# A change to a kernel

A Trainium2 kernel in raw Bass. Each change is traced through the code before it is run; then its result is given, and at the end why.

## The inputs

From the reference program:

~~~python
kernel_name = 'mk_adj_preln_d2_adj_r2_3d5ef0'
~~~

The reference program's inputs, by name, type and shape:

~~~text
x: float32 [3327, 256]
adj: float32 [3327, 3327]
L0_gnn_W_sa: float32 [256, 256]
L0_gnn_a_sa: float32 [1, 512]
L0_gnn_W_gcnb: float32 [256, 256]
L0_gnn_b_gcnb: float32 [256]
L0_gnn_Wa: float32 [1, 512]
L0_gnn_ba: float32 [1]
L0_gnn_Wb: float32 [1, 512]
L0_gnn_bb: float32 [1]
L1_gnn_W_stack: float32 [2, 256, 512]
~~~

## The kernel

This version passes the check below. Parts that the changes do not touch are left out, as marked.

~~~python
from contextlib import ExitStack
import concourse.bass as bass
from concourse import mybir
F32 = mybir.dt.float32
F32R = mybir.dt.float32r
U8 = mybir.dt.uint8
ALU = mybir.AluOpType
ACT = mybir.ActivationFunctionType
AX = mybir.AxisListType.X
P = 128
N = 3327
T = (N + P - 1) // P
NP = T * P
D = 256
K = D // P
PAIRS = T // 2
LAYERS = 2
SLOPE = 0.01
EPS_LN = 1e-5
EPS_DEN = 1e-5
GX = D + 2
HX = D + 4
WC = GX + HX + 2
UNITS = T // 2
HALF_U = 7
C = 512
CHUNKS = (N + C - 1) // C
WIDTH = [C] * (CHUNKS - 1) + [NP - C * (CHUNKS - 1)]
REAL = [C] * (CHUNKS - 1) + [N - C * (CHUNKS - 1)]
BODY = 2 * CHUNKS
LEAD = 14
def ring(slots, last=()):
    def build(steps):
        whole = (steps - len(last)) if last else steps
        return [i % slots for i in range(whole)] + list(last)
    return build
def before(slots, i):
    n = len(slots)
    j = i - 1
    while slots[j % n] != slots[i]:
        j -= 1
    return j
STAGE = ring(6, [3])(UNITS)
WORK1 = ring(5)(UNITS)
HALF1 = ring(3, [1])(UNITS)
SBANK = ring(5)(BODY)
TBANK = ring(2)(BODY)
WORK2 = ring(5)(BODY)
HALF2 = ring(3)(BODY)
def two_graph_blocks(nc, xt, adjt, wx, rows, wst, out):
    ctx = ExitStack()
    with ctx:
        def sb(name, shape, dt):
            return ctx.enter_context(nc.sbuf_tensor(name, shape, dt))
        def sem(name):
            return ctx.enter_context(nc.semaphore(name))
        adj8_d = nc.dram_tensor("adj8_scratch", [T, P, NP], U8).ap()
        whT_d = nc.dram_tensor("whT_scratch", [T, P, 2 * K * P], F32).ap()
        x1_d = nc.dram_tensor("x1_scratch", [T, P, D], F32).ap()
        X = sb("X", [P, T, D], F32)
        RA = sb("RA", [P, T, 516], F32R)
        RB = sb("RB", [P, T * 516], F32R)
        G = RB[:, :].rearrange("p (t c) -> p t c", t=T)
        WsT = RB[:, 0:2 * K * NP].rearrange("p (s k n) -> p s k n", s=2, k=K)
        ROW = sb("ROW", [P, 2, NP], F32)
        SLB = ROW[:, 0, :]
        STG = ROW[:, 1, 0:6 * C].rearrange("p (s c) -> p s c", s=6)
        WRAW0 = ROW[:, 1, 0:2 * WC].rearrange("p (k c) -> p k c", k=K)
        AROW = ROW[:, 1, 2 * WC:2 * WC + 2 * D]
        WRAW1 = ROW[:, 0, 0:K * 2 * D].rearrange("p (k c) -> p k c", k=K)
        AF = sb("AF", [P, 5, C], F32)
        HN = AF[:, 0, :].rearrange("p (h c) -> p h c", h=2)
        FR = sb("FR", [P, 9, C], F32R)
        AH, AL, RR = 0, 3, 6
        HT = [FR[:, 2 * b:2 * b + 2, :].rearrange("p s (k n) -> p s k n", k=K) for b in range(2)]
        WHS = FR[:, 4:6, :].rearrange("p h (s d n) -> p h s d n", s=2, d=K)
        WSL = FR[:, 8, :].rearrange("p (s k c) -> p s k c", s=2, k=K)
        A8 = sb("A8", [P, 2, NP], U8)
        WX = sb("WX", [P, 2, K, WC], F32R)
        PEB = sb("PEB", [P, 2, GX], F32)
        PAB = sb("PAB", [P, 2, GX], F32)
        BIAS = sb("BIAS", [P, GX], F32)
        IDN = sb("IDN", [P, P], F32)
        MV = sb("MV", [P, T, 2], F32)
        BN = sb("BN", [P, 2, 6], F32)
        LNT = sb("LNT", [P, 6, T], F32)
        RSTD, NMR = LNT[:, 4, :], LNT[:, 5, :]
        XA = sb("XA", [P, T, 2], F32)
        SR = sb("SR", [P, T], F32)
        COL = sb("COL", [P, 48], F32)
        WV = COL[:, 0:4].rearrange("p (s k) -> p s k", s=2)
        ZZ = COL[:, 4:8].rearrange("p (h c) -> p h c", h=2)
        SG = COL[:, 8:12].rearrange("p (h c) -> p h c", h=2)
        DN = COL[:, 12:14]
        CA = COL[:, 14:16]
        MX = COL[:, 16:16 + CHUNKS]
        SM = COL[:, 24:40].rearrange("p (h c) -> p h c", h=2)
        NMX = COL[:, 40:42]
        DEN = COL[:, 42:43]
        RIN = COL[:, 43:44]
        AG = COL[:, 44:48].rearrange("p (h c) -> p h c", h=2)
        PS = ctx.enter_context(nc.psum_tensor("PS", [P, 8, C], F32))
        x_in = [sem(f"x_in{i}") for i in range(2)]
        w_in = sem("w_in")
        const_in = sem("const_in")
        ident0 = sem("ident0")
        ident = sem("ident")
# ... lines 108 to 111 left out
        w_ready = sem("w_ready")
# ... lines 113 to 123 left out
        h2_mm = sem("h2_mm")
        slb_done = sem("slb_done")
        ghi_done = sem("ghi_done")
        glo_done = sem("glo_done")
        h2hi_done = sem("h2hi_done")
        h2lo_done = sem("h2lo_done")
        stage_full = [sem(f"stage_full{i}") for i in range(6)]
        s_done = sem("s_done")
        u8_done = sem("u8_done")
        lr_done = sem("lr_done")
        e_done = sem("e_done")
        masked = sem("masked")
        adjr_done = sem("adjr_done")
        hi_done = sem("hi_done")
        lo_done = sem("lo_done")
        mm_done = sem("mm_done")
        first_done = sem("first_done")
        e_copied = sem("e_copied")
        a_copied = sem("a_copied")
# ... lines 143 to 149 left out
        adj8_stored = [sem(f"adj8_stored{i}") for i in range(2)]
# ... lines 151 to 183 left out
        o_read = sem("o_read")
        res_done = sem("res_done")
        x1_back = [sem(f"x1_back{i}") for i in range(2)]
        out_ready = sem("out_ready")
        out_stored = sem("out_stored")
        block = ctx.enter_context(nc.Block())
        stage_uses = [STAGE.count(s) for s in range(6)]
        def staged(pr, u):
            return pr * (16 * stage_uses[STAGE[u]]) + 16 * (STAGE[:u].count(STAGE[u]) + 1)
        @block.sync
        def _(sp):
            sp.sem_inc(whT_stored, 16)
            sp.dma_start(BIAS[:, :], rows[:, 2 * D:2 * D + GX]).then_inc(const_in, 16)
            sp.dma_start(AROW, rows[:, 0:2 * D]).then_inc(w_in, 16)
            sp.dma_start(WRAW0[:, :, 0:GX + D + 2], wx).then_inc(w_in, 16)
            half = 14
            sp.dma_start(X[:, 0:half, :], xt[:, 0:half, :]).then_inc(x_in[0], 16)
            sp.dma_start(X[:, half:T, :], xt[:, half:T, :]).then_inc(x_in[1], 16)
            sp.wait_ge(w_ready, 2)
            with sp.Fori(0, PAIRS) as pr:
                for u in range(UNITS):
                    b = before(STAGE, u)
                    sp.wait_ge(adjr_done, pr * UNITS + (LEAD + b + 1))
                    sp.wait_ge(masked, pr * UNITS + (LEAD + b + 1))
                    reached = sp.to_reg(pr * UNITS + (LEAD + b + 1))
                    sp.wait_ge(w_ready, 2)
                    sp.wait_ge(u8_done, reached)
                    sp.dma_start(STG[:, STAGE[u], :],
                                 adjt[bass.ds(pr, 1), :, 2 * u:2 * u + 2, :].rearrange("o p j i -> p (o j i)"))\
                      .then_inc(stage_full[STAGE[u]], 16)
            sp.wait_ge(s_done, PAIRS * UNITS)
            for i in range(2):
                sp.wait_ge(adj8_stored[i], 16 * PAIRS + 16)
            with sp.Fori(0, LAYERS) as layer:
                reached = sp.to_reg(layer * (PAIRS * BODY) + (LEAD - CHUNKS))
                sp.wait_ge(w_ready, 2)
                sp.wait_ge(t_done, reached)
                sp.dma_start(WRAW1, wst[bass.ds(layer, 1), :, :, :].rearrange("o p k c -> p (o k) c"))\
                  .then_inc(w1_in, 16)
                with sp.Fori(0, PAIRS) as pr:
                    reached = sp.to_reg(layer * PAIRS + pr + (1 + LEAD))
                    sp.wait_ge(w_ready, 2)
                    sp.wait_ge(wtlo_done, reached)
                    sp.dma_start(whT_d[bass.ds(2 * pr, 2), :, :].rearrange("t p f -> p t f"),
                                 FR[:, 4:6, :].bitcast(F32)).then_inc(whT_stored, 16)
                reached = sp.to_reg(layer * (16 * PAIRS) + (16 * PAIRS + 16))
                sp.wait_ge(w_ready, 2)
                sp.wait_ge(whT_stored, reached)
                with sp.Fori(0, PAIRS) as pr:
                    for h in range(2):
                        reached = sp.to_reg(layer * (PAIRS * BODY) + pr * BODY + (LEAD + CHUNKS * (h - 1)))
                        sp.wait_ge(w_ready, 2)
                        sp.wait_ge(sc_done, reached)
                        sp.dma_start(FR[:, RR + h, :].bitcast(F32),
                                     whT_d[bass.ds(2 * pr + h, 1), :, :].rearrange("o p f -> p (o f)"))\
                          .then_inc(whT_full[h], 16)
                        reached = sp.to_reg(layer * (PAIRS * BODY) + pr * BODY + (LEAD + CHUNKS * (h - 1)))
                        sp.wait_ge(w_ready, 2)
                        sp.wait_ge(m_done, reached)
                        sp.dma_start(A8[:, h, :],
                                     adj8_d[bass.ds(2 * pr + h, 1), :, :].rearrange("o p f -> p (o f)"))\
                          .then_inc(adj8_full[h], 16)
            sp.wait_ge(t_done, LEAD + LAYERS * PAIRS * BODY)
            back = ROW[:, :, :].rearrange("p h (t d) -> p (h t) d", d=D)
            for i, (t0, t1) in enumerate(((0, PAIRS), (PAIRS, T))):
# ... lines 249 to 256 left out
              .then_inc(out_stored, 16)
            sp.dma_start(out[full * P:N, :], X[0:N - full * P, full, :]).then_inc(out_stored, 16)
            sp.wait_ge(out_stored, 48)
            sp.wait_ge(x1_stored, 16 * PAIRS)
        @block.gpsimd
        def _(pool):
            pool.sem_inc(u8_done, LEAD)
            pool.sem_inc(alo_done, LEAD)
            nc.gpsimd.memset(IDN[:, :], 0.0).then_inc(ident0, 1)
            nc.gpsimd.memset(RA[:, :, D:D + 1].bitcast(F32), 1.0).then_inc(ones_set, 1)
            nc.gpsimd.memset(RA[:, :, D + 1:D + 2].bitcast(F32), 0.0).then_inc(ones_set, 1)
            pool.wait_ge(ident0, 1)
            nc.gpsimd.affine_select(out=IDN[:, :], in_=IDN[:, :], compare_op=ALU.not_equal, fill=1.0,
                                    base=0, pattern=[[-1, P]], channel_multiplier=1).then_inc(ident, 1)
            pool.wait_ge(slb_done, PAIRS + LEAD)
            pool.wait_ge(h2lo_done, T + LEAD)
            pool.wait_ge(htlo_done, PAIRS)
            with pool.Fori(0, PAIRS) as pr:
                for u in range(UNITS):
                    s = WORK1[u]
                    reached = pool.to_reg(pr * UNITS + (LEAD + before(WORK1, u) + 1))
                    pool.wait_ge(ident, 1)
                    pool.wait_ge(lo_done, reached)
                    nc.gpsimd.tensor_tensor(
                        AF[:, s, :].rearrange("p (j i) -> p j i", j=2),
                        SLB[:, bass.ds(pr * 256, 256)].unsqueeze(1).broadcast_to([P, 2, 256]),
                        SR[:, 2 * u:2 * u + 2].unsqueeze(2).broadcast_to([P, 2, 256]),
                        ALU.add).then_inc(s_done, 1)
                    landed = pool.to_reg(staged(pr, u))
                    stored = pool.to_reg(pr * 16 + 16)
                    pool.wait_ge(ident, 1)
                    if u in (0, HALF_U):
                        pool.wait_ge(adj8_stored[u // HALF_U], stored)
                    pool.wait_ge(stage_full[STAGE[u]], landed)
                    nc.gpsimd.tensor_copy(
                        A8[:, :, 2 * u * P:2 * (u + 1) * P].rearrange("p h (j i) -> p j h i", j=2),
                        STG[:, STAGE[u], :].rearrange("p (j h i) -> p j h i", j=2, h=2)).then_inc(u8_done, 1)
            with pool.Fori(0, LAYERS) as layer:
                with pool.Fori(0, PAIRS) as pr:
                    pool.wait_ge(x_ready, layer * T + pr * 2 + 2)
                    pool.wait_ge(tp1_done, layer * PAIRS + pr + LEAD)
                    reached = pool.to_reg(layer * (PAIRS * BODY) + LEAD)
                    pool.wait_ge(ident, 1)
                    pool.wait_ge(av_done, reached)
                    nc.gpsimd.tensor_copy(HN, X[:, bass.ds(2 * pr, 2), :]).then_inc(hn1_done, 1)
                with pool.Fori(0, PAIRS) as pr:
                    for c in range(BODY):
                        w = WIDTH[c % CHUNKS]
                        pool.wait_ge(ahi_done, layer * (PAIRS * BODY) + pr * BODY + (c + 1))
                        nc.gpsimd.tensor_tensor(FR[:, AL + HALF2[c], 0:w], AF[:, WORK2[c], 0:w],
                                                FR[:, AH + HALF2[c], 0:w].bitcast(F32), ALU.subtract)\
                          .then_inc(alo_done, 1)
        @block.scalar
        def _(act):
            for s in (slb_done, adjr_done, e_copied):
                act.sem_inc(s, LEAD)
            for s in adj8_stored:
                act.sem_inc(s, 16)
            act.wait_ge(ln_in, 1)
            nc.scalar.activation(LNT[:, 1, :], LNT[:, 0, :], ACT.Sqrt).then_inc(ln_sqrt, 1)
            def normalise(pr):
                act.wait_ge(tp_done, pr + LEAD)
                for h in range(2):
                    last = nc.scalar.activation(HN[:, h, :], X[:, bass.ds(2 * pr + h, 1), :].squeeze(1),
                                                ACT.Relu, scale=RSTD[:, bass.ds(2 * pr + h, 1)],
                                                bias=NMR[:, bass.ds(2 * pr + h, 1)])
                last.then_inc(hn_done, 1)
            def transposed_high(pr, b):
                act.wait_ge(tp_done, pr + 1 + LEAD)
                if not isinstance(pr, int):
                    act.wait_ge(h2_mm, pr * 2 - 2 + LEAD)
                nc.scalar.activation(HT[b][:, 0, :, :], PS[:, 4, :].rearrange("p (k n) -> p k n", k=K),
                                     ACT.Copy).then_inc(hthi_done, 1)
            def outputs_high(pr):
                act.wait_ge(sl_mm, pr + 1)
                nc.scalar.activation(SLB[:, bass.ds(pr * 256, 256)], PS[:, 5, 0:256], ACT.Copy)\
                  .then_inc(slb_done, 1)
                for h in range(2):
                    act.wait_ge(g_mm, pr * 2 + (h + 1))
                    nc.scalar.activation(G[:, bass.ds(2 * pr + h, 1), 0:GX].squeeze(1),
                                         PS[:, h, 0:GX], ACT.Copy).then_inc(ghi_done, 1)
                for h in range(2):
                    act.wait_ge(h2_mm, pr * 2 + (h + 1) + LEAD)
                    nc.scalar.activation(RA[:, bass.ds(2 * pr + h, 1), 0:D].squeeze(1),
                                         PS[:, 2 + h, 0:D], ACT.Copy).then_inc(h2hi_done, 1)
            act.wait_ge(ln_done, 1)
            normalise(0)
# ... lines 344 to 347 left out
                    normalise(p2 + (j + 1))
                    transposed_high(p2 + (j + 1), (j + 1) % 2)
                    outputs_high(p2 + j)
            outputs_high(PAIRS - 1)
            def exp1(pr, u):
                q, i = u // UNITS, u % UNITS
                s = AF[:, WORK1[i], :]
                act.wait_ge(lr_done, pr * UNITS + (u + 1))
                nc.scalar.activation(s, s, ACT.Exp, scale=-1.0).then_inc(e_done, 1)
            def high1(pr, u):
                q, i = u // UNITS, u % UNITS
                free = LEAD + q * UNITS + before(HALF1, i) + 1
                act.wait_ge(mm_done, pr * UNITS + free)
                act.wait_ge(stage_full[STAGE[i]], staged(pr + q, i))
                nc.scalar.activation(FR[:, RR + HALF1[i], :], STG[:, STAGE[i], :], ACT.Copy)\
                  .then_inc(adjr_done, 1)
                act.wait_ge(masked, pr * UNITS + (LEAD + u + 1))
                nc.scalar.activation(FR[:, AH + HALF1[i], :], AF[:, WORK1[i], :], ACT.Copy).then_inc(hi_done, 1)
            def store_adj8(pr, part):
                u0, u1 = ((0, HALF_U), (HALF_U, UNITS))[part]
                act.wait_ge(u8_done, pr * UNITS + (LEAD + u1))
                act.dma_start(adj8_d[bass.ds(2 * pr, 2), :, 2 * u0 * P:2 * u1 * P].rearrange("h p f -> p h f"),
                              A8[:, :, 2 * u0 * P:2 * u1 * P]).then_inc(adj8_stored[part], 16)
            def post_copy(pr):
                for h in range(2):
                    if h == 0:
                        act.wait_ge(first_done, pr + 1)
                    else:
                        act.wait_ge(mm_done, pr * UNITS + (LEAD + UNITS))
                    nc.scalar.activation(PEB[:, h, :], PS[:, h, 0:GX], ACT.Copy).then_inc(e_copied, 1)
            def post_gates(pr):
                act.wait_ge(z_ready, pr + 1)
                nc.scalar.activation(SG, ZZ, ACT.Tanh, scale=0.5).then_inc(sg_ready, 1)
            def post_sigmoid(pr):
                act.wait_ge(v_ready, pr + 1)
                nc.scalar.activation(PEB[:, :, 0:D], PEB[:, :, 0:D], ACT.Tanh, scale=0.5).then_inc(th_ready, 1)
            def post_store(pr):
                act.wait_ge(x1_ready, pr + 1)
                act.dma_start(x1_d[bass.ds(2 * pr, 2), :, :].rearrange("t p d -> p t d"),
                              X[:, bass.ds(2 * pr, 2), :]).then_inc(x1_stored, 16)
            def units_act(pr, post, more):
                for u in range(UNITS):
                    if u + 2 < UNITS or more:
                        exp1(pr, u + 2)
                    if u + 1 < UNITS or more:
                        high1(pr, u + 1)
                    if post and u == 0:
                        post_copy(pr - 1)
                    if post and u == 2:
                        store_adj8(pr - 1, 1)
                    if u == HALF_U + 1:
                        store_adj8(pr, 0)
                    if post and u == 1:
                        post_gates(pr - 1)
                    if post and u == 3:
                        post_sigmoid(pr - 1)
                    if post and u == 6:
                        post_store(pr - 1)
            exp1(0, 0)
            exp1(0, 1)
            high1(0, 0)
            units_act(0, False, True)
            with act.Fori(1, PAIRS - 1) as pr:
                units_act(pr, True, True)
            units_act(PAIRS - 1, True, False)
            store_adj8(PAIRS - 1, 1)
            post_copy(PAIRS - 1)
# ... lines 415 to 417 left out
            act.wait_ge(ln_in, 2)
            nc.scalar.activation(LNT[:, 1, :], LNT[:, 0, :], ACT.Sqrt).then_inc(ln_sqrt, 1)
            act.wait_ge(ln_done, 2)
            act.wait_ge(x1_stored, 16 * PAIRS)
# ... lines 422 to 426 left out
            def transposed_high2(base, pr, b):
                act.wait_ge(tp1_done, base + (pr + 1) + LEAD)
                if not isinstance(pr, int):
                    act.wait_ge(wh_mm, base + (pr - 1) + LEAD)
                nc.scalar.activation(HT[b][:, 0, :, :], PS[:, 7, :].rearrange("p (k n) -> p k n", k=K),
                                     ACT.Copy).then_inc(hthi1_done, 1)
            def outputs_high2(base, pr):
                act.wait_ge(ws_mm, base + (pr + 1))
# ... lines 435 to 446 left out
            def exps(tile, h):
                act.wait_ge(max_done, tile + 1)
                for c in range(CHUNKS):
                    r = ROW[:, h, c * C:c * C + REAL[c]]
                    nc.scalar.activation(r, r, ACT.Exp, bias=NMX[:, h:h + 1], accum_out=SM[:, h, c:c + 1])\
                      .then_inc(p_done, 1)
            def high2(chunks, c):
                w, s = WIDTH[c % CHUNKS], HALF2[c]
                act.wait_ge(m_done, chunks + (LEAD + c + 1))
                act.wait_ge(av_done, chunks + (LEAD + before(HALF2, c) + 1))
                nc.scalar.activation(FR[:, AH + s, 0:w], AF[:, WORK2[c], 0:w], ACT.Copy).then_inc(ahi_done, 1)
            def steps_act(chunks, tile, more):
                for h in range(2):
                    for c in range(CHUNKS):
                        high2(chunks, h * CHUNKS + c)
                    if h == 0 or more:
                        exps(tile + (h + 1), 1 - h)
                    act.wait_ge(av_done, chunks + (LEAD + CHUNKS * (h + 1)))
                    act.wait_ge(rin_done, tile + (h + 1))
                    nc.scalar.activation(PEB[:, h, 0:D], PS[:, 7, D:2 * D], ACT.Copy, scale=RIN)\
                      .then_inc(right_done, 1)
            with act.Fori(0, LAYERS) as layer:
                base = layer * PAIRS
                act.wait_ge(av_done, layer * (PAIRS * BODY) + LEAD)
                transposed_high2(base, 0, 0)
                with act.Fori(0, (PAIRS - 1) // 2) as half:
# ... lines 473 to 482 left out
        def _(dve):
# ... lines 484 to 487 left out
            for side in range(2):
                nc.vector.tensor_tensor(PEB[:, :, 0:D] if side == 0 else PAB[:, :, 0:D],
                                        WRAW0[:, :, GX:GX + D],
                                        AROW[:, side * D:(side + 1) * D].unsqueeze(1).broadcast_to([P, K, D]),
                                        ALU.mult).then_inc(wv_step, 1)
            dve.wait_ge(wv_step, 2)
            nc.vector.reduce_sum(WV[:, 0, :], PEB[:, :, 0:D], AX).then_inc(wv_step, 1)
            nc.vector.reduce_sum(WV[:, 1, :], PAB[:, :, 0:D], AX).then_inc(wv_step, 1)
            dve.wait_ge(wv_step, 4)
            nc.vector.tensor_copy(WRAW0[:, :, GX + D + 2:GX + D + 3], WV[:, 1, :].unsqueeze(2)).then_inc(wv_step, 1)
            nc.vector.memset(WRAW0[:, :, GX + D + 3:WC], 0.0).then_inc(wv_step, 1)
            nc.vector.tensor_copy(WSL[:, 0, :, :], WV[:, 0, :].unsqueeze(2).broadcast_to([P, K, P]))\
              .then_inc(wv_step, 1)
            dve.wait_ge(wv_step, 7)
            nc.vector.tensor_copy(WX[:, 0, :, :], WRAW0).then_inc(wv_step, 1)
            nc.vector.tensor_tensor(WSL[:, 1, :, :], WV[:, 0, :].unsqueeze(2).broadcast_to([P, K, P]),
                                    WSL[:, 0, :, :].bitcast(F32), ALU.subtract).then_inc(w_ready, 1)
            dve.wait_ge(wv_step, 8)
            nc.vector.tensor_tensor(WX[:, 1, :, :], WRAW0, WX[:, 0, :, :].bitcast(F32), ALU.subtract)\
              .then_inc(w_ready, 1)
            def statistics(pr, count):
                for h in range(2):
                    last = nc.vector.bn_stats(BN[:, h, :], X[:, bass.ds(2 * pr + h, 1), :].squeeze(1))
                last.then_inc(stat, 1)
                reached = dve.to_reg(count + 1)
                dve.wait_ge(w_ready, 2)
                dve.wait_ge(stat, reached)
                for h in range(2):
                    last = nc.vector.bn_aggr(AG[:, h, :], BN[:, h, :])
                last.then_inc(stat2, 1)
                dve.wait_ge(stat2, count + 1)
                nc.vector.tensor_copy(MV[:, bass.ds(2 * pr, 2), :], AG).then_inc(stat3, 1)
                reached = dve.to_reg(count + 1)
                dve.wait_ge(w_ready, 2)
                dve.wait_ge(stat3, reached)
            def scales(n):
                v, sq, r, t = (LNT[:, i, :] for i in range(4))
                step = n * 6
                nc.vector.tensor_scalar(v, MV[:, :, 1], EPS_LN, None, ALU.add).then_inc(ln_in, 1)
                dve.wait_ge(ln_sqrt, n + 1)
                nc.vector.reciprocal(r, sq).then_inc(ln_step, 1)
                dve.wait_ge(ln_step, step + 1)
                nc.vector.tensor_tensor(t, v, r, ALU.mult).then_inc(ln_step, 1)
                dve.wait_ge(ln_step, step + 2)
                nc.vector.tensor_tensor(t, t, sq, ALU.add).then_inc(ln_step, 1)
                dve.wait_ge(ln_step, step + 3)
                nc.vector.tensor_scalar(t, t, 0.5, None, ALU.mult).then_inc(ln_step, 1)
                dve.wait_ge(ln_step, step + 4)
                nc.vector.reciprocal(RSTD, t).then_inc(ln_step, 1)
                dve.wait_ge(ln_step, step + 5)
                nc.vector.tensor_tensor(NMR, MV[:, :, 0], RSTD, ALU.mult).then_inc(ln_step, 1)
                dve.wait_ge(ln_step, step + 6)
                nc.vector.tensor_scalar(NMR, NMR, -1.0, None, ALU.mult).then_inc(ln_done, 1)
            dve.wait_ge(x_in[0], 16)
            with dve.Fori(0, 7) as pr:
# ... lines 543 to 547 left out
            def transposed_low(pr, b):
                dve.wait_ge(hthi_done, pr + 1)
                nc.vector.tensor_tensor(HT[b][:, 1, :, :], PS[:, 4, :].rearrange("p (k n) -> p k n", k=K),
                                        HT[b][:, 0, :, :].bitcast(F32), ALU.subtract).then_inc(htlo_done, 1)
            def outputs_low(pr):
                for h in range(2):
                    g = G[:, bass.ds(2 * pr + h, 1), :].squeeze(1)
                    dve.wait_ge(ghi_done, pr * 2 + (h + 1))
                    nc.vector.tensor_tensor(g[:, GX:2 * GX], PS[:, h, 0:GX], g[:, 0:GX].bitcast(F32),
                                            ALU.subtract).then_inc(glo_done, 1)
                for h in range(2):
                    ra = RA[:, bass.ds(2 * pr + h, 1), :].squeeze(1)
                    dve.wait_ge(h2hi_done, pr * 2 + (h + 1))
                    nc.vector.tensor_copy(XA[:, bass.ds(2 * pr + h, 1), :].squeeze(1), PS[:, 2 + h, D:D + 2])
                    nc.vector.tensor_copy(SR[:, bass.ds(2 * pr + h, 1)], PS[:, 2 + h, D + 2:D + 3])
                    nc.vector.tensor_tensor(ra[:, GX:GX + D], PS[:, 2 + h, 0:D], ra[:, 0:D].bitcast(F32),
                                            ALU.subtract).then_inc(h2lo_done, 1)
            transposed_low(0, 0)
            with dve.Fori(0, (PAIRS - 1) // 2) as half:
                p2 = half * 2
                for j in range(2):
                    transposed_low(p2 + (j + 1), (j + 1) % 2)
                    outputs_low(p2 + j)
            outputs_low(PAIRS - 1)
            def leaky1(pr, u):
                s = AF[:, WORK1[u % UNITS], :]
                dve.wait_ge(s_done, pr * UNITS + (u + 1))
                nc.vector.scalar_tensor_tensor(s, s, SLOPE, s, ALU.mult, ALU.max).then_inc(lr_done, 1)
            def mask1(pr, u):
                q, i = u // UNITS, u % UNITS
                s = AF[:, WORK1[i], :]
                dve.wait_ge(e_done, pr * UNITS + (u + 1))
                dve.wait_ge(stage_full[STAGE[i]], staged(pr + q, i))
                nc.vector.tensor_tensor(s, s, STG[:, STAGE[i], :], ALU.mult).then_inc(masked, 1)
            def low1(pr, u):
                dve.wait_ge(hi_done, pr * UNITS + (u + 1))
                nc.vector.tensor_tensor(FR[:, AL + HALF1[u], :], AF[:, WORK1[u], :],
                                        FR[:, AH + HALF1[u], :].bitcast(F32), ALU.subtract).then_inc(lo_done, 1)
            def post_bias(pr):
                for h in range(2):
                    if h == 0:
                        dve.wait_ge(first_done, pr + 1)
                    else:
                        dve.wait_ge(mm_done, pr * UNITS + (LEAD + UNITS))
                    nc.vector.tensor_tensor(PAB[:, h, :], PS[:, 2 + h, 0:GX], BIAS[:, :], ALU.add)\
                      .then_inc(a_copied, 1)
                dve.wait_ge(a_copied, pr * 2 + (LEAD + 2))
                dve.wait_ge(e_copied, pr * 2 + (LEAD + 2))
                nc.vector.tensor_tensor(ZZ, PAB[:, :, D:GX], XA[:, bass.ds(2 * pr, 2), :], ALU.add)\
                  .then_inc(z_ready, 1)
                nc.vector.tensor_scalar(DN, PEB[:, :, D], EPS_DEN, None, ALU.add).then_inc(post1, 1)
            def post_mix(pr):
                dve.wait_ge(post1, pr * 6 + 1)
                nc.vector.reciprocal(DN, DN).then_inc(post1, 1)
                dve.wait_ge(sg_ready, pr + 1)
                nc.vector.tensor_scalar(SG, SG, 0.5, 0.5, ALU.mult, ALU.add).then_inc(post1, 1)
                dve.wait_ge(post1, pr * 6 + 3)
                nc.vector.tensor_tensor(CA, SG[:, :, 0], DN, ALU.mult).then_inc(post1, 1)
                for h in range(2):
                    last = nc.vector.tensor_scalar(PAB[:, h, 0:D], PAB[:, h, 0:D], SG[:, h, 1:2], None, ALU.mult)
# ... lines 608 to 613 left out
            def post_x1(pr):
                x = X[:, bass.ds(2 * pr, 2), :]
                dve.wait_ge(th_ready, pr + 1)
                nc.vector.scalar_tensor_tensor(x, PEB[:, :, 0:D], 0.5, x, ALU.mult, ALU.add).then_inc(post1, 1)
                dve.wait_ge(post1, pr * 6 + 6)
                nc.vector.tensor_scalar(x, x, 0.5, None, ALU.add).then_inc(x1_ready, 1)
                reached = dve.to_reg(pr + 1)
                dve.wait_ge(w_ready, 2)
                dve.wait_ge(x1_ready, reached)
                statistics(pr, PAIRS + pr)
            def units_dve(pr, post, more):
                for u in range(UNITS):
                    if u + 2 < UNITS or more:
# ... lines 627 to 646 left out
            scales(1)
            nc.vector.memset(ROW[:, :, N:NP], 0.0).then_inc(pad_zero, 1)
            def transposed_low2(base, pr, b):
                dve.wait_ge(hthi1_done, base + (pr + 1))
                nc.vector.tensor_tensor(HT[b][:, 1, :, :], PS[:, 7, :].rearrange("p (k n) -> p k n", k=K),
                                        HT[b][:, 0, :, :].bitcast(F32), ALU.subtract).then_inc(htlo1_done, 1)
# ... lines 653 to 669 left out
            def evacuate(chunks, tile, c):
                h, k = c // CHUNKS, c % CHUNKS
                if k == 0:
                    dve.wait_ge(t_done, chunks + (LEAD + (h - 1) * CHUNKS))
                dve.wait_ge(sc_done, chunks + (LEAD + c + 1))
                nc.vector.tensor_scalar(ROW[:, h % 2, k * C:k * C + REAL[k]], PS[:, SBANK[c % BODY], 0:REAL[k]],
                                        1.0, None, ALU.mult, ALU.max, accum_out=MX[:, k:k + 1])\
                  .then_inc(ev_done, 1)
            def maximum(chunks, tile, h):
                dve.wait_ge(ev_done, chunks + (LEAD + (h + 1) * CHUNKS))
                nc.vector.reduce_max(NMX[:, h % 2:h % 2 + 1], MX, AX, negate=True).then_inc(max_done, 1)
                reached = dve.to_reg(tile + (h + 1))
                dve.wait_ge(w_ready, 2)
                dve.wait_ge(max_done, reached)
            def mask2(chunks, tile, c):
                h, k = c // CHUNKS, c % CHUNKS
                w = WIDTH[k]
                dve.wait_ge(t_done, chunks + (LEAD + c + 1))
                if k == 0:
                    dve.wait_ge(adj8_full[h], (tile + 2) * 8)
                dve.wait_ge(alo_done, chunks + (LEAD + before(WORK2, c) + 1))
                nc.vector.tensor_tensor(AF[:, WORK2[c], 0:w], PS[:, 5 + TBANK[c], 0:w],
                                        A8[:, h, k * C:k * C + w], ALU.mult).then_inc(m_done, 1)
            def post2(tile, h, x):
                dve.wait_ge(right_done, tile + (h + 1))
                nc.vector.scalar_tensor_tensor(PAB[:, h, 0:D], PS[:, 7, 0:D], RIN, PEB[:, h, 0:D],
                                               ALU.mult, ALU.add).then_inc(o_read, 1)
                dve.wait_ge(o_read, tile + (h + 1) + LEAD)
                nc.vector.tensor_tensor(PAB[:, h, 0:D], PAB[:, h, 0:D], x, ALU.add).then_inc(res_done, 1)
                dve.wait_ge(res_done, tile + (h + 1))
                nc.vector.scalar_tensor_tensor(x, PAB[:, h, 0:D], SLOPE, PAB[:, h, 0:D], ALU.mult, ALU.max)\
                  .then_inc(x_ready, 1)
            def row_sum(chunks, tile, h):
                dve.wait_ge(p_done, chunks + (h + 1) * CHUNKS)
                nc.vector.reduce_sum(DEN, SM[:, h, 0:CHUNKS], AX).then_inc(sum_step, 1)
                dve.wait_ge(sum_step, tile + (h + 1))
                nc.vector.reciprocal(RIN, DEN).then_inc(rin_done, 1)
# ... lines 707 to 749 left out
        def _(pe):
            for s in (tp_done, h2_mm, mm_done, tp1_done, wh_mm, sc_done, t_done, av_done):
                pe.sem_inc(s, LEAD)
            def product3(out, stationary, moving, n0=None):
                passes = [(0, 0), (0, 1), (1, 0)]
                for k in range(K):
                    for i, (a, b) in enumerate(passes):
                        last = nc.tensor.matmul(out, stationary(a, k), moving(b, k),
                                                start=(k == 0 and i == 0), stop=(k == K - 1 and i == 2))
                return last
            def transpose_pair(bank):
                for k in range(K):
                    for h in range(2):
                        last = nc.tensor.transpose(PS[:, bank, (2 * k + h) * P:(2 * k + h + 1) * P],
                                                   HN[:, h, k * P:(k + 1) * P], IDN[:, :])
                return last
            def transpose0(pr):
                pe.wait_ge(hn_done, pr + 1)
                transpose_pair(4).then_inc(tp_done, 1)
            def products0(pr, b):
                pe.wait_ge(slb_done, pr + LEAD)
                product3(PS[:, 5, 0:256], lambda a, k: WSL[:, a, k, :], lambda c, k: HT[b][:, c, k, :])\
                    .then_inc(sl_mm, 1)
                for h in range(2):
                    pe.wait_ge(glo_done, pr * 2 + LEAD)
                    product3(PS[:, h, 0:GX], lambda a, k: HT[b][:, a, k, h * P:(h + 1) * P],
                             lambda c, k: WX[:, c, k, 0:GX]).then_inc(g_mm, 1)
                for h in range(2):
                    pe.wait_ge(h2lo_done, pr * 2 + LEAD)
                    product3(PS[:, 2 + h, 0:HX], lambda a, k: HT[b][:, a, k, h * P:(h + 1) * P],
                             lambda c, k: WX[:, c, k, GX:GX + HX]).then_inc(h2_mm, 1)
            pe.wait_ge(ident, 1)
            pe.wait_ge(w_ready, 2)
            transpose0(0)
            with pe.Fori(0, (PAIRS - 1) // 2) as half:
# ... lines 785 to 791 left out
            pe.wait_ge(glo_done, T + LEAD)
            pe.wait_ge(h2lo_done, T + LEAD)
            pe.wait_ge(ones_set, 2)
            with pe.Fori(0, PAIRS) as pr:
                for u in range(UNITS):
                    s = HALF1[u]
                    pe.wait_ge(adjr_done, pr * UNITS + (LEAD + u + 1))
                    pe.wait_ge(lo_done, pr * UNITS + (LEAD + u + 1))
                    for h in range(2):
                        if u == 0:
                            pe.wait_ge(e_copied, pr * 2 + (LEAD + h - 1))
                            pe.wait_ge(a_copied, pr * 2 + (LEAD + h - 1))
                        for jj in range(2):
                            j = 2 * u + jj
                            first, final = j == 0, j == T - 1
                            i0 = (2 * jj + h) * P
                            e_hi, e_lo, adj = (FR[:, r + s, i0:i0 + P] for r in (AH, AL, RR))
                            nc.tensor.matmul(PS[:, h, 0:GX], e_hi, RA[:, j, 0:GX], start=first, stop=False)
                            nc.tensor.matmul(PS[:, h, 0:D], e_hi, RA[:, j, GX:GX + D], start=False, stop=False)
                            nc.tensor.matmul(PS[:, h, 0:GX], e_lo, RA[:, j, 0:GX], start=False, stop=final)
                            nc.tensor.matmul(PS[:, 2 + h, 0:GX], adj, G[:, j, 0:GX], start=first, stop=False)
                            last = nc.tensor.matmul(PS[:, 2 + h, 0:GX], adj, G[:, j, GX:2 * GX],
                                                    start=False, stop=final)
                        if h == 1:
                            last.then_inc(mm_done, 1)
                        elif u == UNITS - 1:
                            last.then_inc(first_done, 1)
            def transpose2(base, pr):
                pe.wait_ge(hn1_done, base + (pr + 1))
                transpose_pair(7).then_inc(tp1_done, 1)
# ... lines 822 to 840 left out
            def scores(chunks, tile, c):
                h, k = c // CHUNKS % 2, c % CHUNKS
                if k == 0:
                    pe.wait_ge(whT_full[h], (tile + (c // CHUNKS - h) + 2) * 8)
                pe.wait_ge(ev_done, chunks + (LEAD + c - c % BODY + before(SBANK, c % BODY) + 1))
                wht = FR[:, RR + h, :].rearrange("p (s d n) -> p s d n", s=2, d=K)
                product3(PS[:, SBANK[c % BODY], 0:WIDTH[k]], lambda a, d: wht[:, a, d, :],
                         lambda b, d: WsT[:, b, d, k * C:k * C + WIDTH[k]]).then_inc(sc_done, 1)
            def transposes(chunks, c):
                h, k = c // CHUNKS, c % CHUNKS
                pe.wait_ge(p_done, chunks + (c + 1))
                pe.wait_ge(m_done, chunks + (LEAD + before(TBANK, c) + 1))
                for b in range(WIDTH[k] // P):
                    last = nc.tensor.transpose(PS[:, 5 + TBANK[c], b * P:(b + 1) * P],
                                               ROW[:, h, k * C + b * P:k * C + (b + 1) * P], IDN[:, :])
                last.then_inc(t_done, 1)
            def weigh(chunks, tile, c):
                h, k = c // CHUNKS, c % CHUNKS
                pe.wait_ge(alo_done, chunks + (LEAD + c + 1))
                if k == 0:
                    pe.wait_ge(o_read, tile + h + LEAD)
                blocks = WIDTH[k] // P
                for b in range(blocks):
                    j = k * (C // P) + b
                    hi, lo = (FR[:, r + HALF2[c], b * P:(b + 1) * P] for r in (AH, AL))
                    nc.tensor.matmul(PS[:, 7, :], hi, RA[:, j, 0:2 * D], start=(j == 0), stop=False)
                    last = nc.tensor.matmul(PS[:, 7, 0:D], lo, RA[:, j, 0:D], start=False, stop=(j == T - 1))
                last.then_inc(av_done, 1)
            def steps_pe(chunks, tile, more):
                for h in range(2):
                    lead = h == 0 or more
# ... lines 872 to 904 left out
def kernel(x, adj, L0_gnn_W_sa, L0_gnn_a_sa, L0_gnn_W_gcnb, L0_gnn_b_gcnb, L0_gnn_Wa, L0_gnn_ba,
# ... lines 906 to 909 left out
    x, adj = np.asarray(x), np.asarray(adj)
# ... lines 911 to 913 left out
    adjt = np.zeros((NP, NP), adj.dtype)
    adjt[:N, :N] = adj
    adjt = np.ascontiguousarray(adjt.reshape(PAIRS, 2 * P, T, P).transpose(0, 3, 2, 1))
# ... lines 917 to 920 left out
    rows = np.concatenate([np.asarray(L0_gnn_a_sa)[0], np.asarray(L0_gnn_b_gcnb), np.asarray(L0_gnn_ba),
                           np.asarray(L0_gnn_bb)])
    rows = np.ascontiguousarray(np.broadcast_to(rows, (P, rows.size)))
# ... lines 924 to 926 left out
    args = [nc.dram_tensor(n, a.shape, mybir.dt.from_np(a.dtype), kind="ExternalInput").ap()
            for n, a in arrays.items()]
    out = nc.dram_tensor("out", (N, D), F32, kind="ExternalOutput").ap()
# ... lines 930 to 933 left out
~~~

## The check

Each version is built for the chip and then run in the instruction-level simulator with its race detector on. The run must end, and the outputs must be finite and agree with the reference within bounds. A version can fail by a data race, a semaphore race, a deadlock, NaN or inf, wrong values, a read of memory that it has not written, or a refusal by the build. The simulator fills memory that was never written with NaN and refuses most reads of bytes that still belong to an earlier tile.

## Change 1, to the kernel above

~~~diff
--- before.py
+++ after.py
@@ -40,12 +40,14 @@
     while slots[j % n] != slots[i]:
         j -= 1
     return j
-STAGE = ring(6, [3])(UNITS)
-WORK1 = ring(5)(UNITS)
+STAGES = 5
+AHEAD = 1
+STAGE = [0, 1, 2, 3, 4, 0, 1, 2, 3, 0, 1, 2, 3]
+WORK1 = ring(7)(UNITS)
 HALF1 = ring(3, [1])(UNITS)
 SBANK = ring(5)(BODY)
 TBANK = ring(2)(BODY)
-WORK2 = ring(5)(BODY)
+WORK2 = ring(4)(BODY)
 HALF2 = ring(3)(BODY)
 def two_graph_blocks(nc, xt, adjt, wx, rows, wst, out):
     ctx = ExitStack()
@@ -64,29 +66,30 @@
         WsT = RB[:, 0:2 * K * NP].rearrange("p (s k n) -> p s k n", s=2, k=K)
         ROW = sb("ROW", [P, 2, NP], F32)
         SLB = ROW[:, 0, :]
-        STG = ROW[:, 1, 0:6 * C].rearrange("p (s c) -> p s c", s=6)
         WRAW0 = ROW[:, 1, 0:2 * WC].rearrange("p (k c) -> p k c", k=K)
         AROW = ROW[:, 1, 2 * WC:2 * WC + 2 * D]
         WRAW1 = ROW[:, 0, 0:K * 2 * D].rearrange("p (k c) -> p k c", k=K)
-        AF = sb("AF", [P, 5, C], F32)
+        AF = sb("AF", [P, 4, C], F32)
+        W1 = [ROW[:, 1, s * C:(s + 1) * C] for s in range(6)] + [AF[:, 0, :]]
         HN = AF[:, 0, :].rearrange("p (h c) -> p h c", h=2)
-        FR = sb("FR", [P, 9, C], F32R)
+        FR = sb("FR", [P, 6 + STAGES, C], F32R)
         AH, AL, RR = 0, 3, 6
         HT = [FR[:, 2 * b:2 * b + 2, :].rearrange("p s (k n) -> p s k n", k=K) for b in range(2)]
         WHS = FR[:, 4:6, :].rearrange("p h (s d n) -> p h s d n", s=2, d=K)
-        WSL = FR[:, 8, :].rearrange("p (s k c) -> p s k c", s=2, k=K)
+        STG = FR[:, 6:6 + STAGES, :]
+        WSL = FR[:, 4, :].rearrange("p (s k c) -> p s k c", s=2, k=K)
         A8 = sb("A8", [P, 2, NP], U8)
         WX = sb("WX", [P, 2, K, WC], F32R)
         PEB = sb("PEB", [P, 2, GX], F32)
         PAB = sb("PAB", [P, 2, GX], F32)
-        BIAS = sb("BIAS", [P, GX], F32)
         IDN = sb("IDN", [P, P], F32)
-        MV = sb("MV", [P, T, 2], F32)
         BN = sb("BN", [P, 2, 6], F32)
-        LNT = sb("LNT", [P, 6, T], F32)
+        BIAS = AF[:, 1, 0:GX]
+        XA = AF[:, 1, GX:GX + 2 * T].rearrange("p (t c) -> p t c", t=T)
+        SR = AF[:, 1, GX + 2 * T:GX + 3 * T]
+        MV = AF[:, 2, 0:2 * T].rearrange("p (t c) -> p t c", t=T)
+        LNT = AF[:, 2, 2 * T:8 * T].rearrange("p (s t) -> p s t", s=6)
         RSTD, NMR = LNT[:, 4, :], LNT[:, 5, :]
-        XA = sb("XA", [P, T, 2], F32)
-        SR = sb("SR", [P, T], F32)
         COL = sb("COL", [P, 48], F32)
         WV = COL[:, 0:4].rearrange("p (s k) -> p s k", s=2)
         ZZ = COL[:, 4:8].rearrange("p (h c) -> p h c", h=2)
@@ -127,13 +130,12 @@
         glo_done = sem("glo_done")
         h2hi_done = sem("h2hi_done")
         h2lo_done = sem("h2lo_done")
-        stage_full = [sem(f"stage_full{i}") for i in range(6)]
+        stage_full = [sem(f"stage_full{i}") for i in range(STAGES)]
         s_done = sem("s_done")
         u8_done = sem("u8_done")
         lr_done = sem("lr_done")
         e_done = sem("e_done")
         masked = sem("masked")
-        adjr_done = sem("adjr_done")
         hi_done = sem("hi_done")
         lo_done = sem("lo_done")
         mm_done = sem("mm_done")
@@ -187,30 +189,18 @@
         out_ready = sem("out_ready")
         out_stored = sem("out_stored")
         block = ctx.enter_context(nc.Block())
-        stage_uses = [STAGE.count(s) for s in range(6)]
+        stage_uses = [STAGE.count(s) for s in range(STAGES)]
         def staged(pr, u):
             return pr * (16 * stage_uses[STAGE[u]]) + 16 * (STAGE[:u].count(STAGE[u]) + 1)
         @block.sync
         def _(sp):
             sp.sem_inc(whT_stored, 16)
-            sp.dma_start(BIAS[:, :], rows[:, 2 * D:2 * D + GX]).then_inc(const_in, 16)
+            sp.dma_start(BIAS, rows[:, 2 * D:2 * D + GX]).then_inc(const_in, 16)
             sp.dma_start(AROW, rows[:, 0:2 * D]).then_inc(w_in, 16)
             sp.dma_start(WRAW0[:, :, 0:GX + D + 2], wx).then_inc(w_in, 16)
             half = 14
             sp.dma_start(X[:, 0:half, :], xt[:, 0:half, :]).then_inc(x_in[0], 16)
             sp.dma_start(X[:, half:T, :], xt[:, half:T, :]).then_inc(x_in[1], 16)
-            sp.wait_ge(w_ready, 2)
-            with sp.Fori(0, PAIRS) as pr:
-                for u in range(UNITS):
-                    b = before(STAGE, u)
-                    sp.wait_ge(adjr_done, pr * UNITS + (LEAD + b + 1))
-                    sp.wait_ge(masked, pr * UNITS + (LEAD + b + 1))
-                    reached = sp.to_reg(pr * UNITS + (LEAD + b + 1))
-                    sp.wait_ge(w_ready, 2)
-                    sp.wait_ge(u8_done, reached)
-                    sp.dma_start(STG[:, STAGE[u], :],
-                                 adjt[bass.ds(pr, 1), :, 2 * u:2 * u + 2, :].rearrange("o p j i -> p (o j i)"))\
-                      .then_inc(stage_full[STAGE[u]], 16)
             sp.wait_ge(s_done, PAIRS * UNITS)
             for i in range(2):
                 sp.wait_ge(adj8_stored[i], 16 * PAIRS + 16)
@@ -260,7 +250,6 @@
             sp.wait_ge(x1_stored, 16 * PAIRS)
         @block.gpsimd
         def _(pool):
-            pool.sem_inc(u8_done, LEAD)
             pool.sem_inc(alo_done, LEAD)
             nc.gpsimd.memset(IDN[:, :], 0.0).then_inc(ident0, 1)
             nc.gpsimd.memset(RA[:, :, D:D + 1].bitcast(F32), 1.0).then_inc(ones_set, 1)
@@ -271,26 +260,37 @@
             pool.wait_ge(slb_done, PAIRS + LEAD)
             pool.wait_ge(h2lo_done, T + LEAD)
             pool.wait_ge(htlo_done, PAIRS)
-            with pool.Fori(0, PAIRS) as pr:
+            def load(pr, u):
+                q, i = u // UNITS, u % UNITS
+                if not (isinstance(pr, int) and u < STAGES):
+                    b = q * UNITS + before(STAGE, i)
+                    read = pool.to_reg(pr * UNITS + (LEAD + b + 1))
+                    pool.wait_ge(ident, 1)
+                    pool.wait_ge(mm_done, read)
+                    pool.wait_ge(u8_done, read)
+                    pool.wait_ge(ident, 1)
+                pool.dma_start(STG[:, STAGE[i], :],
+                               adjt[bass.ds(pr + q, 1), :, 2 * i:2 * i + 2, :].rearrange("o p j i -> p (o j i)"))\
+                    .then_inc(stage_full[STAGE[i]], 16)
+            def add1(pr, u):
+                reached = pool.to_reg(pr * UNITS + (LEAD + u // UNITS * UNITS + before(WORK1, u % UNITS) + 1))
+                pool.wait_ge(ident, 1)
+                pool.wait_ge(lo_done, reached)
+                nc.gpsimd.tensor_tensor(
+                    W1[WORK1[u]].rearrange("p (j i) -> p j i", j=2),
+                    SLB[:, bass.ds(pr * 256, 256)].unsqueeze(1).broadcast_to([P, 2, 256]),
+                    SR[:, 2 * u:2 * u + 2].unsqueeze(2).broadcast_to([P, 2, 256]),
+                    ALU.add).then_inc(s_done, 1)
+            def units_pool(pr, more):
                 for u in range(UNITS):
-                    s = WORK1[u]
-                    reached = pool.to_reg(pr * UNITS + (LEAD + before(WORK1, u) + 1))
-                    pool.wait_ge(ident, 1)
-                    pool.wait_ge(lo_done, reached)
-                    nc.gpsimd.tensor_tensor(
-                        AF[:, s, :].rearrange("p (j i) -> p j i", j=2),
-                        SLB[:, bass.ds(pr * 256, 256)].unsqueeze(1).broadcast_to([P, 2, 256]),
-                        SR[:, 2 * u:2 * u + 2].unsqueeze(2).broadcast_to([P, 2, 256]),
-                        ALU.add).then_inc(s_done, 1)
-                    landed = pool.to_reg(staged(pr, u))
-                    stored = pool.to_reg(pr * 16 + 16)
-                    pool.wait_ge(ident, 1)
-                    if u in (0, HALF_U):
-                        pool.wait_ge(adj8_stored[u // HALF_U], stored)
-                    pool.wait_ge(stage_full[STAGE[u]], landed)
-                    nc.gpsimd.tensor_copy(
-                        A8[:, :, 2 * u * P:2 * (u + 1) * P].rearrange("p h (j i) -> p j h i", j=2),
-                        STG[:, STAGE[u], :].rearrange("p (j h i) -> p j h i", j=2, h=2)).then_inc(u8_done, 1)
+                    add1(pr, u)
+                    if u + AHEAD < UNITS or more:
+                        load(pr, u + AHEAD)
+            for u in range(AHEAD):
+                load(0, u)
+            with pool.Fori(0, PAIRS - 1) as pr:
+                units_pool(pr, True)
+            units_pool(PAIRS - 1, False)
             with pool.Fori(0, LAYERS) as layer:
                 with pool.Fori(0, PAIRS) as pr:
                     pool.wait_ge(x_ready, layer * T + pr * 2 + 2)
@@ -308,7 +308,7 @@
                           .then_inc(alo_done, 1)
         @block.scalar
         def _(act):
-            for s in (slb_done, adjr_done, e_copied):
+            for s in (slb_done, u8_done, e_copied):
                 act.sem_inc(s, LEAD)
             for s in adj8_stored:
                 act.sem_inc(s, 16)
@@ -351,18 +351,24 @@
             outputs_high(PAIRS - 1)
             def exp1(pr, u):
                 q, i = u // UNITS, u % UNITS
-                s = AF[:, WORK1[i], :]
+                s = W1[WORK1[i]]
                 act.wait_ge(lr_done, pr * UNITS + (u + 1))
                 nc.scalar.activation(s, s, ACT.Exp, scale=-1.0).then_inc(e_done, 1)
+            def bytes1(pr, u):
+                q, i = u // UNITS, u % UNITS
+                act.wait_ge(stage_full[STAGE[i]], staged(pr + q, i))
+                if i in (0, HALF_U):
+                    act.wait_ge(adj8_stored[i // HALF_U], pr * 16 + (q + 1) * 16)
+                nc.scalar.activation(
+                    A8[:, :, 2 * i * P:2 * (i + 1) * P].rearrange("p h (j i) -> p j h i", j=2),
+                    STG[:, STAGE[i], :].bitcast(F32).rearrange("p (j h i) -> p j h i", j=2, h=2), ACT.Copy)\
+                  .then_inc(u8_done, 1)
             def high1(pr, u):
                 q, i = u // UNITS, u % UNITS
                 free = LEAD + q * UNITS + before(HALF1, i) + 1
+                act.wait_ge(masked, pr * UNITS + (LEAD + u + 1))
                 act.wait_ge(mm_done, pr * UNITS + free)
-                act.wait_ge(stage_full[STAGE[i]], staged(pr + q, i))
-                nc.scalar.activation(FR[:, RR + HALF1[i], :], STG[:, STAGE[i], :], ACT.Copy)\
-                  .then_inc(adjr_done, 1)
-                act.wait_ge(masked, pr * UNITS + (LEAD + u + 1))
-                nc.scalar.activation(FR[:, AH + HALF1[i], :], AF[:, WORK1[i], :], ACT.Copy).then_inc(hi_done, 1)
+                nc.scalar.activation(FR[:, AH + HALF1[i], :], W1[WORK1[i]], ACT.Copy).then_inc(hi_done, 1)
             def store_adj8(pr, part):
                 u0, u1 = ((0, HALF_U), (HALF_U, UNITS))[part]
                 act.wait_ge(u8_done, pr * UNITS + (LEAD + u1))
@@ -390,6 +396,7 @@
                     if u + 2 < UNITS or more:
                         exp1(pr, u + 2)
                     if u + 1 < UNITS or more:
+                        bytes1(pr, u + 1)
                         high1(pr, u + 1)
                     if post and u == 0:
                         post_copy(pr - 1)
@@ -405,6 +412,7 @@
                         post_store(pr - 1)
             exp1(0, 0)
             exp1(0, 1)
+            bytes1(0, 0)
             high1(0, 0)
             units_act(0, False, True)
             with act.Fori(1, PAIRS - 1) as pr:
@@ -570,18 +578,18 @@
                     outputs_low(p2 + j)
             outputs_low(PAIRS - 1)
             def leaky1(pr, u):
-                s = AF[:, WORK1[u % UNITS], :]
+                s = W1[WORK1[u % UNITS]]
                 dve.wait_ge(s_done, pr * UNITS + (u + 1))
                 nc.vector.scalar_tensor_tensor(s, s, SLOPE, s, ALU.mult, ALU.max).then_inc(lr_done, 1)
             def mask1(pr, u):
                 q, i = u // UNITS, u % UNITS
-                s = AF[:, WORK1[i], :]
+                s = W1[WORK1[i]]
                 dve.wait_ge(e_done, pr * UNITS + (u + 1))
                 dve.wait_ge(stage_full[STAGE[i]], staged(pr + q, i))
-                nc.vector.tensor_tensor(s, s, STG[:, STAGE[i], :], ALU.mult).then_inc(masked, 1)
+                nc.vector.tensor_tensor(s, s, STG[:, STAGE[i], :].bitcast(F32), ALU.mult).then_inc(masked, 1)
             def low1(pr, u):
                 dve.wait_ge(hi_done, pr * UNITS + (u + 1))
-                nc.vector.tensor_tensor(FR[:, AL + HALF1[u], :], AF[:, WORK1[u], :],
+                nc.vector.tensor_tensor(FR[:, AL + HALF1[u], :], W1[WORK1[u]],
                                         FR[:, AH + HALF1[u], :].bitcast(F32), ALU.subtract).then_inc(lo_done, 1)
             def post_bias(pr):
                 for h in range(2):
@@ -589,7 +597,7 @@
                         dve.wait_ge(first_done, pr + 1)
                     else:
                         dve.wait_ge(mm_done, pr * UNITS + (LEAD + UNITS))
-                    nc.vector.tensor_tensor(PAB[:, h, :], PS[:, 2 + h, 0:GX], BIAS[:, :], ALU.add)\
+                    nc.vector.tensor_tensor(PAB[:, h, :], PS[:, 2 + h, 0:GX], BIAS, ALU.add)\
                       .then_inc(a_copied, 1)
                 dve.wait_ge(a_copied, pr * 2 + (LEAD + 2))
                 dve.wait_ge(e_copied, pr * 2 + (LEAD + 2))
@@ -795,7 +803,6 @@
             with pe.Fori(0, PAIRS) as pr:
                 for u in range(UNITS):
                     s = HALF1[u]
-                    pe.wait_ge(adjr_done, pr * UNITS + (LEAD + u + 1))
                     pe.wait_ge(lo_done, pr * UNITS + (LEAD + u + 1))
                     for h in range(2):
                         if u == 0:
@@ -805,7 +812,8 @@
                             j = 2 * u + jj
                             first, final = j == 0, j == T - 1
                             i0 = (2 * jj + h) * P
-                            e_hi, e_lo, adj = (FR[:, r + s, i0:i0 + P] for r in (AH, AL, RR))
+                            e_hi, e_lo = (FR[:, r + s, i0:i0 + P] for r in (AH, AL))
+                            adj = STG[:, STAGE[u], i0:i0 + P]
                             nc.tensor.matmul(PS[:, h, 0:GX], e_hi, RA[:, j, 0:GX], start=first, stop=False)
                             nc.tensor.matmul(PS[:, h, 0:D], e_hi, RA[:, j, GX:GX + D], start=False, stop=False)
                             nc.tensor.matmul(PS[:, h, 0:GX], e_lo, RA[:, j, 0:GX], start=False, stop=final)
~~~

### Trace

1. The diff, hunk by hunk.
 - Tables: STAGE becomes a five-slot list, WORK1 seven slots, WORK2 four; STAGES = 5 and AHEAD = 1 are new.
 - Buffers: AF shrinks to 4 rows and FR grows to 11. W1 is six rows of ROW[:,1] plus AF[:,0]. STG becomes FR[:,6:11] and WSL becomes FR[:,4]. BIAS, XA, SR move into AF[:,1]; MV, LNT into AF[:,2].
 - Semaphores: five stage_full; adjr_done removed.
 - Sync: BIAS operand; the adjacency load loop is removed.
 - Pool: `load`, `add1`, `units_pool` added; the byte copy and the u8_done preset removed.
 - Scalar: presets u8_done; gains bytes1; high1 loses the RR copy.
 - Vector: W1 operands, bitcast STG, new BIAS.
 - Tensor: drops the adjr_done wait and reads `adj` from STG.

2. Space, in bytes per partition. X 26624, RA 53664, RB 53664, ROW 26624, AF 8192, FR 22528, A8 6656, WX 8320, PEB and PAB 4128, IDN 512, BN 48, COL 192. The sum is 211152, against about 208 KiB. It fits, by about 1,600 bytes.

3. Tables. UNITS = 13, PAIRS = 13. STAGE slots 0 to 3 are used three times per pair and slot 4 once, so `staged` advances 48 or 16 per pair. WORK1 is 0..6 then 0..5. WORK2 ends 12→0, 13→1, so `before(WORK2, 0)` is -2. All indices stay in range: 6·512 = 3072 ≤ 3328 in ROW.

4. Does W1 in ROW[:,1] overwrite WRAW0 or AROW too early? The first add1 follows `pool.wait_ge(slb_done, PAIRS + LEAD)`. That counts Scalar copies after sl_mm, and the Tensor queue passed `pe.wait_ge(w_ready, 2)` first. w_ready comes from the Vector reads of WRAW0, so the bytes are free. W1 slot 6 is HN's row; `pool.wait_ge(htlo_done, PAIRS)` covers the last transposed pair.

5. Is WSL in FR[:,4] overwritten while the products read it? FR[:,4] is next written by low1 of unit 1, behind hi_done. Scalar reaches that only after `act.wait_ge(sl_mm, pr + 1)` for all pairs. HT occupies FR[:,0:4], so there is no overlap.

6. Small tables in AF. In the first block W1 touches only AF[:,0], so BIAS, XA, SR, MV and LNT in rows 1 and 2 survive. In the second block mask2 writes rows 1 and 2, and its inputs follow products made from every pair's x_ready, which follows the first block's last use. Some of those Scalar lines are left out (422 to 426), so nothing is built on them.

7. Operand legality. The load now writes an F32R tile from `adjt`. The Trainium skill's DMA page says a float32r destination always casts and that a cast during DMA needs the GpSimd path; the load is issued by `pool.dma_start`, so it is legal. bytes1 reads SBUF fp32 and writes SBUF uint8 on Scalar, outside PSUM's four-byte rule.

8. Waits lost with the removed Sync loop: adjr_done, masked and u8_done guarded slot reuse. The replacement waits `mm_done` and `u8_done` at `read`. mm_done of a unit follows its lo_done, hi_done and hence `act.wait_ge(masked, ...)`, so the Vector read is covered too. The cover holds wherever those waits are emitted.

9. A8 reuse. bytes1 for unit 0 of the next pair waits adj8_stored[0] ≥ 16·pr + 32; store_adj8(pr, 0) was issued at u = 8 of this pair, before u = 12. For unit 7 the wait is 16·pr + 16 on part 1, whose store went out at u = 2. No self-block arises there.

10. Deadlock in the first trips? Pool runs load(0,0), add1(0), load(1), add1(1), and so on. In trip 0, load of unit 1 waits mm_done and u8_done ≥ 14 - 3 + 1 = 12, met by the presets of 14. load of unit 5 (slot 0) comes after add1(4) and needs unit 0's matmuls, which need additions 0 to 2 at most on Scalar's printed order. Later reuse distance is 4: load(u + 1) needs unit u - 3, whose Scalar work follows exp1(u - 2), already added. The printed lines show no cycle; units_dve is partly left out.

11. When does `load` skip its waits? The condition is `if not (isinstance(pr, int) and u < STAGES)`. Three call forms exist.
 - `load(0, u)` for u = 0 only: pr is int 0, slot 0 is fresh. Skipping is right.
 - Inside `pool.Fori(0, PAIRS - 1)`: pr is a register value, so the waits are emitted.
 - `units_pool(PAIRS - 1, False)`: pr is the Python int 12. For u + AHEAD = 1, 2, 3, 4 the condition sees an int and u < 5, so both waits are skipped, though these slots are in use from pair 11.

12. Does some other line order load(12, 1)? It writes STG slot 1. The previous user of slot 1 is pair 11 unit 10, since STAGE[10] = 1. Its readers are bytes1 (Scalar), mask1 (Vector) and the `adj` matmuls (Tensor).
 What Pool has observed before that load:
 - load(11, 13), the last in the Fori: i = 0, before(STAGE, 0) = -4, b = 9. It waits mm_done and u8_done ≥ 143 + 14 + 10 = 167, meaning pair 11 through unit 9.
 - add1(12, 0): before(WORK1, 0) = -6, lo_done ≥ 156 + 14 - 5 = 165, meaning pair 11 through unit 7.
 Neither reaches unit 10. The intended wait was 156 + 14 - 3 + 1 = 168. So the DMA write is unordered with unit 10's bytes1 on Scalar and its `adj` matmuls on Tensor.

13. The next ones: add1(12, 1) has lo_done ≥ 166, unit 8. Then load(12, 2) overwrites slot 2, last used by pair 11 unit 11; load(12, 3) hits slot 3, unit 12, after lo_done of unit 9. load(12, 4) hits slot 4, last used by pair 11 unit 4, and that one is covered by what Pool already saw. Units 5 onward emit waits again.

14. Is this also a semaphore fault? stage_full[2] gets load(12, 2)'s increments while pair 11 unit 11's waits on it may be pending, so that is unordered as well. The data write lands before its completion increments, so the memory conflict is met first. Wrong adjacency reaching unit 10's matmuls is possible on some timings, but the lack of order exists on every schedule.

15. Weighing. Buffers, space, legality and the steady-state waits close. The last pair's peeled call is caught by a test meant for the first pair, leaving loads of slots 1 to 3 without cover against readers of pair 11 units 10 to 12. The forecast is a data race on FR rows 7 to 9 at the start of the last pair, reported ahead of any stage_full race or value error.

Verdict before the run: it fails with a data race (chance of passing: 4 in 100).

### Result

The version failed with a data race.

~~~text
RaceCondition: Single-core race (core 0)
WRITE(FR) without proper synchronization with prior op READ(FR) which is Activation instruction #645, but this WRITE is only synchronized with Activation instructions through #642. The current op is SDMA packets on SWDGE queue 0 (qPoolDynamic) engines 0,1,2,3,4,5,6,7,8,9,10,11,12,13,14,15 (#157 on engine 0).
Prior Instruction I-1117 : ACT Activation wait:S[stage_full1]>=R[Activation_tmp_1097] out=[dt.uint8@A8_set+2560:[[6656, 128], [128, 2], [3328, 2], [1, 128]]] in=[dt.float32@FR_set+3584:[[5632, 128], [1, 512]], 0, 1, 0] func=ActivationFunctionType.Copy  update:S[u8_done]++1
Current Instruction I-390 :  PL DMACopy out=[dt.float32r@FR_set+3584:[[5632, 128], [1, 512]]] in=[dt.float32@adjt_set+10224128:[[6656, 128], [1, 512]]] queue=qPoolDynamic mode=Copy oob_is_err=True cce_op=AluOpType.bypass single_packet=False ant_dge_precooked=False  update:S[stage_full1]+=16
~~~

## Trying a fix

Step 12 found this fault. FR+3584 is row 7, STG slot 1; adjt+10224128 is pair 12 unit 1, hence `load(12, 1)`; A8+2560 places Activation #645 in pair 11 unit 10. The skip must apply to pair 0 only, which also restores the waits for slots 2 to 4.

~~~diff
--- before.py
+++ after.py
@@ -263,5 +263,5 @@
             def load(pr, u):
                 q, i = u // UNITS, u % UNITS
-                if not (isinstance(pr, int) and u < STAGES):
+                if not (isinstance(pr, int) and pr == 0 and u < STAGES):
                     b = q * UNITS + before(STAGE, i)
                     read = pool.to_reg(pr * UNITS + (LEAD + b + 1))
~~~

`load(12, 1)` now waits for 168 on mm_done and u8_done, so unit 10's matmuls, mask and byte copy come first; slots 2 and 3 wait for 169 and 170. The slot distances equal those of earlier pairs, so no new deadlock is expected, and no buffer grows. The risk is a fault that this race hid in the second block, where WORK2 has four slots and small tables share AF, partly behind left-out lines. Chance of passing: 84 in 100.

The patched version passed the check.

The pass confirms that `load` skipped waits it needed: with them emitted for pair 12, the race is gone and no other fault shows in this check, though the patched version was not run on a chip. The patch cures the fault and keeps the whole change. Only pair 12's loads of units 1 to 3 lose the unordered start. Its wait for unit 4 asks for 162, which Pool had already passed. The offset A8+2560 by itself gives only unit 10, in any pair; that the pair is 11 follows from what Pool had already waited for, `mm_done` through pair 11 unit 9, which matches Activation #642 (`high1` of unit 9), three before #645. No other printed place needs mending.

## Why change 1 failed

The rule that decides the case is that a write must be ordered after every earlier read of the same bytes; the race message itself states it.

In the original kernel the sync loop waited `adjr_done`, `masked` and `u8_done` before every adjacency load, in every trip, with no test that could skip them.

The result on a chip could be wrong too: the Trainium skill's architecture page calls unsynchronised concurrent access to one memory a real hazard, since the engines run independently.

The trace in hindsight. Step 11 decided it, and step 12's 167, 165 and 168 recount correctly.

Step 10 is false in "Later reuse distance is 4: load(u + 1) needs unit u - 3": units 5 to 8 reuse a slot from 5 units back, and unit 4 from 13. Only units 9 to 12 and the next pair's 0 to 3 have distance 4.

Step 6 rests partly on left-out lines, and step 10 on a partly hidden `units_dve`; the patched version's pass in the simulator supports the conclusions of both, without settling a chip. Step 14's second fault, on stage_full[2], follows from the same skipped waits: the increments were ordered neither after Scalar's and Vector's waits nor after the increments that those waits count. The failing run stopped before it, and the patched version reports none.

To carry over. When a loop's last trip is peeled by calling a shared helper with a Python int, check every `isinstance(pr, int)` test in it. A shortcut meant for the first trip can drop slot-reuse waits in the last.
